# A change to a kernel

A Trainium2 kernel in Tile. Each change is traced through the code before it is run; then its result is given, and at the end why.

## The inputs

From the reference program:

~~~python
kernel_name = 'mk_flamingo_gated_d2_seqx_r4_77c49c'
~~~

The reference program's inputs, by name, type and shape:

~~~text
x: float32 [4, 512, 512]
ctx_2048: float32 [4, 512, 512]
mask_BxS2_bf1: bool [4, 512]
g_xattn: float32 [2]
g_ffn: float32 [2]
L0_ffn_w1: float32 [2048, 512]
L0_ffn_w2: float32 [512, 2048]
L1_xattn_Wq: float32 [512, 512]
L1_xattn_Wk: float32 [512, 128]
L1_xattn_Wv: float32 [512, 128]
L1_xattn_Wo: float32 [512, 512]
L1_ffn_router_w: float32 [8, 512]
L1_ffn_gate_w: float32 [8, 512, 352]
L1_ffn_up_w: float32 [8, 512, 352]
L1_ffn_down_w: float32 [8, 352, 512]
L1_ffn_s_gate_w: float32 [512, 704]
L1_ffn_s_gate_b: float32 [704]
L1_ffn_s_up_w: float32 [512, 704]
L1_ffn_s_up_b: float32 [704]
L1_ffn_s_down_w: float32 [704, 512]
L1_ffn_s_down_b: float32 [512]
~~~

## The kernel

This version passes the check below. Parts that the changes do not touch are left out, as marked.

~~~python
import math
from contextlib import ExitStack
import concourse.bass as bass
import concourse.tile as tile
from concourse import bass_isa, mybir
from concourse._compat import with_exitstack
from concourse.bass_types import dram_disjoint_views
from concourse.masks import make_identity
F32 = mybir.dt.float32
BF16 = mybir.dt.bfloat16
I32 = mybir.dt.int32
I16 = mybir.dt.int16
U8 = mybir.dt.uint8
AF = mybir.ActivationFunctionType
ALU = mybir.AluOpType
AX = mybir.AxisListType
PSUM = bass.MemoryType.PSUM
P = 128
B, S, D = 4, 512, 512
NT = B * S // P
TB = S // P
DC = D // P
INNER = 4 * D
IC = INNER // P
NH, NG, DH = 16, 4, 32
HPG = NH // NG
E, I = 8, 352
ICH = ((0, 128), (128, 128), (256, 96))
MT = 2 * B * S // P + E - 1
RW = D + 2
WR = 2 * DC * I + len(ICH) * D
SH = (3 * P, 2 * P + P // 2)
SWR = tuple(2 * DC * n + 3 * D for n in SH)
LN_EPS = 1e-5
FP8_MAX = 448.0
BIG = 1e30
# ... lines 37 to 59 left out
):
    nc = tc.nc
    const = ctx.enter_context(tc.tile_pool(name="const", bufs=1))
    small = ctx.enter_context(tc.tile_pool(name="small", bufs=4))
    ps_big = ctx.enter_context(tc.tile_pool(name="ps_big", bufs=3, space=PSUM))
    ps_acc = ctx.enter_context(tc.tile_pool(name="ps_acc", bufs=2, space=PSUM))
    def big(name):
        return ps_big.tile([P, 2, 512], F32, tag="big", name=name)
    def acc(name):
        return ps_acc.tile([P, 512], F32, tag="acc", name=name)
    ident = const.tile([P, P], F32, name="ident")
    make_identity(nc, ident)
    ones = const.tile([P, P], F32, name="ones")
    nc.gpsimd.memset(ones, 1.0)
    mhalf = const.tile([P, 4], F32, name="mhalf")
    nc.gpsimd.memset(mhalf, -0.5)
    x_sb = const.tile([P, NT, D], F32, name="x_sb")
    x_t = x.rearrange("(t p) d -> p t d", p=P)
    out_t = out[: B * S, :].rearrange("(t p) d -> p t d", p=P)
    gates = const.tile([P, 4], F32, name="gates")
    tg = const.tile([P, 4], F32, name="tg")
    moew = ctx.enter_context(tc.tile_pool(name="moew", bufs=1))
    def place(k, name, dtype=F32):
        n = SWR[0] if k == 0 else WR
        return moew.tile([P, n if dtype == F32 else 2 * n], dtype, tag=f"place_{k}", name=name)
    kv = place(0, "kv")
    kT = kv[:, : B * S].rearrange("p (b s) -> p b s", b=B)
    v_sb = kv[:, B * S : 2 * B * S].rearrange("p (t n) -> p t n", n=NG * DH)
    mk = const.tile([P, B, TB], F32, name="mk")
    mbias = const.tile([P, B, TB], F32, name="mbias")
    def layer_norm_stats(b, tag):
        t0 = b * TB
        mv = small.tile([P, TB, 2], F32, tag="mv", name=f"mv_{tag}_{t0}")
        for i in range(TB):
            st = small.tile([P, 6], F32, tag="st", name=f"st_{tag}_{t0 + i}")
            nc.vector.bn_stats(st, x_sb[:, t0 + i, :])
            nc.vector.bn_aggr(mv[:, i, :], st)
        ve = small.tile([P, TB], F32, tag="ve", name=f"ve_{tag}_{t0}")
        nc.vector.tensor_scalar_add(ve, mv[:, :, 1], LN_EPS)
        rstd = small.tile([P, TB], F32, tag="rstd", name=f"rstd_{tag}_{t0}")
        nc.gpsimd.tensor_tensor(rstd, ve, mhalf, ALU.pow)
        return mv, rstd
    def layer_norm(dst, t, i, mv, rstd):
        nc.vector.tensor_scalar(
            dst, x_sb[:, t, :], mv[:, i, 0:1], rstd[:, i : i + 1], ALU.subtract, ALU.mult
        )
    def fp8_round(y, e):
        nc.vector.tensor_scalar(
            e.bitcast(I32), y.bitcast(I32), 0x7F800000, None, ALU.bitwise_and
        )
        nc.vector.tensor_scalar(e, e, 2.0**-6, 1.5 * 2.0**20, ALU.max, ALU.mult)
        nc.vector.tensor_tensor(y, y, e, ALU.add)
        nc.vector.tensor_tensor(y, y, e, ALU.subtract)
    def split3(dst, src, rest):
        nc.scalar.copy(dst[:, 0, :], src)
        nc.vector.tensor_tensor(rest, src, dst[:, 0, :], ALU.subtract)
        nc.scalar.copy(dst[:, 1, :], rest)
        nc.vector.tensor_tensor(dst[:, 2, :], rest, dst[:, 1, :], ALU.subtract)
    row_tables = place(1, "row_tables", BF16)
    by_key, *by_query = (
        row_tables[:, n * NG * S : (n + 1) * NG * S].rearrange("p (g s) -> p g s", g=NG)
        for n in range(3)
    )
    pick = row_tables[:, 3 * NG * S : 3 * NG * S + B * P].rearrange("p (b q) -> p b q", b=B)
    def tables(pool):
        place_i = pool.tile([P, 1], I32, name="place_i")
        nc.gpsimd.iota(place_i, [[0, 1]], base=0, channel_multiplier=1)
        nc.vector.tensor_single_scalar(place_i, place_i, 31, ALU.bitwise_and)
        place = pool.tile([P, 1], F32, name="place")
        nc.vector.tensor_copy(place, place_i)
        base = pool.tile([P, 1], F32, name="base")
        for i in range(HPG):
            nc.gpsimd.memset(base[32 * i : 32 * i + 32, :], 2.0 ** (-0.5 * (i + 1)))
        def col(name):
            return pool.tile([P, 1], F32, name=name)
        part = [col(f"part_{r}") for r in range(3)]
        for r in range(3):
            nc.vector.tensor_scalar(part[r], place, float(r), None, ALU.is_equal)
        own = [col(f"own_{b}") for b in range(B)]
        for b in range(B):
            nc.vector.tensor_scalar(own[b], place, 3.0 + b, None, ALU.is_equal)
        no_mask, late = col("no_mask"), col("late")
        nc.vector.tensor_scalar(late, place, 3.0, None, ALU.is_ge)
        nc.vector.tensor_scalar(no_mask, place, 3.0 + B, None, ALU.is_ge)
        nc.vector.tensor_tensor(no_mask, no_mask, late, ALU.subtract)
        nc.vector.tensor_scalar_add(no_mask, no_mask, 1.0)
# ... lines 146 to 148 left out
        for n in range(2):
            nc.gpsimd.tensor_copy(
                by_query[n], no_mask.unsqueeze(2).to_broadcast([P, NG, S])
            )
        ali = pool.tile([P, S], F32, name="ali")
# ... lines 154 to 157 left out
        ali3 = pool.tile([P, 3, S], BF16, name="ali3")
        ali_rest = pool.tile([P, S], F32, name="ali_rest")
# ... lines 160 to 163 left out
        times = col("times")
        for g in range(NG):
            nc.vector.tensor_scalar(times, late, 1.0 - 4.0**-g, 4.0**-g, ALU.mult, ALU.add)
            nc.vector.tensor_scalar_mul(by_key[:, g, :], ali, times)
        mrow8 = pool.tile([B, S], U8, name="mrow8")
        nc.sync.dma_start(out=mrow8, in_=mask_row.rearrange("o b s -> (o b) s"))
        mrow = pool.tile([B, S], BF16, name="mrow")
        nc.vector.tensor_scalar(mrow, mrow8, -1.0, 2.0**100, ALU.add, ALU.mult)
        for i in range(HPG):
            o = 32 * i + 3
            nc.sync.dma_start(
                out=by_key[o : o + B, :, :], in_=mrow.unsqueeze(1).to_broadcast([B, NG, S])
            )
    with ExitStack() as l0:
        w12 = l0.enter_context(tc.tile_pool(name="w12", bufs=1))
        w1q = place(2, "w1q", BF16)[:, : DC * INNER]
        w2q = w12.tile([P, IC * D], BF16, name="w2q")
        wmean = w12.tile([P, 2], F32, name="wmean")
        with ExitStack() as ph:
            cpool = ph.enter_context(tc.tile_pool(name="cpool", bufs=3))
            apool = ph.enter_context(tc.tile_pool(name="apool", bufs=2))
            wkv = ph.enter_context(tc.tile_pool(name="wkv", bufs=1))
            bpool = ph.enter_context(tc.tile_pool(name="bpool", bufs=2))
            state = {}
            pin = tc.keep_in_program_order
            def load_batch(b):
                c = cpool.tile([P, DC, S], F32, tag="ctx", name=f"ctx_{b}")
                nc.sync.dma_start(out=c, in_=ctxT[b].rearrange("(c p) n -> p c n", p=P))
                state["ctx", b] = c
            def load_rows(b):
                nc.sync.dma_start(
                    out=x_sb[:, b * TB : (b + 1) * TB, :], in_=x_t[:, b * TB : (b + 1) * TB, :]
                )
# ... lines 197 to 201 left out
            wk_sb = wkv.tile([P, DC, NG * DH], F32, name="wk_sb")
            wv_sb = wkv.tile([P, DC, NG * DH], F32, name="wv_sb")
            nc.sync.dma_start(out=wk_sb, in_=wk.rearrange("(c p) n -> p c n", p=P))
            nc.sync.dma_start(out=wv_sb, in_=wv.rearrange("(c p) n -> p c n", p=P))
            mk8 = wkv.tile([P, B, TB], U8, name="mk8")
            nc.sync.dma_start(out=mk8, in_=mask_col)
            nc.vector.tensor_copy(mk, mk8)
            cnt_ps = acc("cnt_ps")
            nc.tensor.matmul(
                cnt_ps[:, : B * TB],
                lhsT=ones,
# ... lines 213 to 216 left out
            anyk = wkv.tile([P, B], F32, name="anyk")
# ... lines 218 to 225 left out
            def load_weight(stg, k, src):
                rows = src.shape[0] // (4 * P)
                for c in range(4):
                    w = stg.tile([P, 2048], F32, tag="stage", name=f"stage_{k}_{c}")
                    nc.sync.dma_start(
                        out=w.rearrange("p (a f) -> p a f", a=rows),
                        in_=src[c * rows * P : (c + 1) * rows * P, :].rearrange(
                            "(a p) f -> p a f", p=P
                        ),
                    )
                    state["stage", k, c] = w
                state["sums", k] = small.tile([P, 4], F32, tag="wsum", name=f"wsum_{k}")
            def weight_sum(k, c, dst):
                nc.scalar.activation(
                    dst[:, c * 2048 : (c + 1) * 2048],
                    state["stage", k, c],
                    AF.Abs,
                    accum_out=state["sums", k][:, c : c + 1],
                )
            def weight_mean(k):
                tot = small.tile([P, 1], F32, tag="wtot", name=f"wtot_{k}")
                nc.vector.tensor_reduce(tot, state["sums", k], AX.X, ALU.add)
                tot_ps = acc(f"tot_ps_{k}")
                nc.tensor.matmul(tot_ps[:, 0:1], lhsT=ones, rhs=tot, start=True, stop=True)
                nc.vector.tensor_scalar(
                    wmean[:, k : k + 1], tot_ps[:, 0:1], 1.0 / (INNER * D), 1e-5, ALU.mult, ALU.max
                )
                state["wscale", k] = small.tile([P, 1], F32, tag="wscale", name=f"wscale_{k}")
                nc.vector.reciprocal(state["wscale", k], wmean[:, k : k + 1])
            def weight_round(k, c, dst):
                w = dst[:, c * 2048 : (c + 1) * 2048]
                nc.scalar.mul(w.bitcast(I16), state["stage", k, c], state["wscale", k])
                nc.vector.tensor_scalar(w, w.bitcast(I16), -1.0, 1.0, ALU.max, ALU.min)
            def cross_context(b):
                c = state["ctx", b]
                k_ps = acc(f"k_ps_{b}")
                for dc in range(DC):
                    nc.tensor.matmul(
                        k_ps,
                        lhsT=wk_sb[:, dc, :],
# ... lines 266 to 272 left out
                for kc in range(TB):
                    for dc in range(DC):
                        nc.tensor.matmul(
                            v_ps[:, kc * P : (kc + 1) * P],
                            lhsT=c[:, dc, kc * P : (kc + 1) * P],
# ... lines 278 to 286 left out
                am = small.tile([P, 16], F32, tag="cam", name=f"cam_{b}", bufs=2)
                nc.vector.tensor_reduce(am, cb, AX.X, ALU.max, apply_absolute_value=True)
                safe = small.tile([P, 16], F32, tag="csafe", name=f"csafe_{b}", bufs=2)
                nc.gpsimd.partition_all_reduce(safe, am, P, bass_isa.ReduceOp.max)
                nc.vector.tensor_scalar_max(safe, safe, 1e-6)
                up = small.tile([P, 16], F32, tag="cup", name=f"cup_{b}", bufs=2)
# ... lines 293 to 296 left out
                for dc in range(DC):
                    ns = slice(dc * 4, dc * 4 + 4)
                    nc.vector.tensor_tensor(
                        cb[:, ns, :], cb[:, ns, :], up[:, ns].unsqueeze(2).to_broadcast([P, 4, P]),
                        ALU.mult,
                    )
                    e = apool.tile([P, 512], F32, tag="e", name=f"ce_{b}_{dc}")
# ... lines 304 to 307 left out
            def cross_stats(b):
                state["a", b] = layer_norm_stats(b, "a")
            def cross_rows(t):
                v = apool.tile([P, D], F32, tag="v", name=f"va_{t}", bufs=3)
                layer_norm(v, t, t % TB, *state["a", t // TB])
                vb = v.rearrange("p (c q) -> p c q", q=P)
                am = small.tile([P, DC], F32, tag="xam", name=f"xam_{t}")
                nc.vector.tensor_reduce(am, vb, AX.X, ALU.max, apply_absolute_value=True)
                nc.vector.tensor_scalar_max(am, am, 1e-4)
                up = small.tile([P, DC], F32, tag="xup", name=f"xup_{t}")
# ... lines 318 to 324 left out
                e = apool.tile([P, 512], F32, tag="e", name=f"xe_{t}")
# ... lines 326 to 329 left out
            def cross_product(t):
                v, cq = state.pop(("va", t)), state["ctx", t // TB]
                tp = acc(f"tpa_{t}")
                for dc in range(DC):
                    nc.tensor.transpose(
                        tp[:, dc * P : (dc + 1) * P], v[:, dc * P : (dc + 1) * P], ident
                    )
                vT = apool.tile([P, DC, P], F32, tag="vT", name=f"vTa_{t}")
                nc.scalar.copy(vT, tp.rearrange("p (c q) -> p c q", q=P))
                o_ps = big(f"oa_{t}")
                for dc in range(DC):
                    nc.tensor.matmul(
                        o_ps[:, 0, :],
                        lhsT=vT[:, dc, :],
                        rhs=cq[:, dc, :],
# ... lines 345 to 347 left out
                nc.vector.scalar_tensor_tensor(
                    x_sb[:, t, :], o_ps[:, 0, :], tg[:, 0:1], x_sb[:, t, :], ALU.mult, ALU.add
                )
            wout = w12.tile([P, 2], F32, name="wout")
            def scales_left(k):
                o = wout[:, k : k + 1]
                nc.vector.tensor_scalar_mul(o, wmean[:, k : k + 1], 1.0 / 127.0)
                if k == 1:
                    nc.vector.tensor_tensor(o, o, tg[:, 2:3], ALU.mult)
            def norm_scale(ss, n, times, width, tag):
                c = small.tile([P, TB], F32, tag="nc", name=f"nc_{tag}")
                nc.vector.tensor_scalar(
                    c[:, :n], ss, 1e-24 / times, times / width, ALU.max, ALU.mult
                )
                nc.gpsimd.tensor_tensor(c[:, :n], c[:, :n], mhalf[:, :n], ALU.pow)
                return c
            def row_stats(t):
                i = t % TB
                if i == 0:
                    state["mv"] = small.tile([P, TB, 2], F32, tag="mv", name=f"mv_b_{t}")
                mv = state["mv"]
                st = small.tile([P, 6], F32, tag="st", name=f"st_b_{t}")
# ... lines 370 to 373 left out
                ve = small.tile([P, TB], F32, tag="ve", name=f"ve_b_{t}")
                nc.vector.tensor_scalar_add(ve, mv[:, :, 1], LN_EPS)
                rstd = small.tile([P, TB], F32, tag="rstd", name=f"rstd_b_{t}")
                nc.gpsimd.tensor_tensor(rstd, ve, mhalf, ALU.pow)
                state["norm", t // TB] = mv, rstd
            def row_norm(t):
                b, i = divmod(t, TB)
                mv, rstd = state["norm", b]
                if i == 0:
                    state["am", b] = small.tile([P, TB], F32, tag="bam", name=f"bam_{b}")
                v = bpool.tile([P, D], F32, tag="vb", name=f"vb_{t}", bufs=6)
# ... lines 385 to 391 left out
                msq = small.tile([P, TB], F32, tag="msq", name=f"msq_{b}", bufs=2)
# ... lines 393 to 397 left out
                qs = small.tile([P, TB], F32, tag="nqs", name=f"nqs_x{b}", bufs=2)
# ... lines 399 to 402 left out
            def turn(dst, src):
                nc.sync.dma_start_transpose(out=dst, in_=src)
            def to_bf16(q):
                w = q.bitcast(BF16)
                nc.vector.tensor_scalar(w, q, -128.0, 127.0, ALU.max, ALU.min)
                return w
            def row_quant(t):
                b, i = divmod(t, TB)
                xq = bpool.tile([P, D], I16, tag="xq", name=f"xq_{t}")
                pin(nc.scalar.mul(xq, state.pop(("vb", t)), state["qs", b][:, i : i + 1]))
                xqT = bpool.tile([P, DC, P], I16, tag="xqT", name=f"xqT_{t}", bufs=3)
                turn(xqT, xq)
                state["xqT", t] = xqT
            def row_ready(t):
                state["xqT", t] = to_bf16(state["xqT", t])
            def hidden(t):
                xqT, osc = state.pop(("xqT", t)), state["am", t // TB][:, t % TB : t % TB + 1]
                h = state["hpool"].tile([P, INNER], F32, tag="h", name=f"h_{t}")
                for m in range(2):
                    h_ps = big(f"h_ps_{t}_{m}")
                    for n in range(2):
                        o = (2 * m + n) * 512
                        for dc in range(DC):
                            nc.tensor.matmul(
                                h_ps[:, n, :],
                                lhsT=xqT[:, dc, :],
# ... lines 429 to 442 left out
            def hidden_scales(t):
                h = state["h", t]
                hq = state["hpool"].tile([P, INNER], I16, tag="hq", name=f"hq_{t}")
                hss = small.tile([P, 1], F32, tag="hss", name=f"hss_{t}")
                pin(nc.scalar.activation(hq.bitcast(BF16), h, AF.Square, accum_out=hss))
                ham = small.tile([P, 1], F32, tag="ham", name=f"ham_{t}")
# ... lines 449 to 451 left out
                qs = small.tile([P, 1], F32, tag="hqs", name=f"hqs_{t}")
# ... lines 453 to 456 left out
            def hidden_quant(t):
                h, (hq, qs, osc) = state.pop(("h", t)), state.pop(("hq", t))
                pin(nc.scalar.mul(hq, h, qs))
                hqT = state["hpool"].tile([P, IC, P], I16, tag="hqT", name=f"hqT_{t}")
                turn(hqT, hq)
                state["hqT", t] = hqT, osc
            def down(t):
                hqT, osc = state.pop(("hqT", t))
                hqT = to_bf16(hqT)
                o_ps = acc(f"ob_{t}")
                for c in range(IC):
                    nc.tensor.matmul(
                        o_ps,
                        lhsT=hqT[:, c, :],
                        rhs=w2q[:, c * D : (c + 1) * D],
# ... lines 472 to 474 left out
                nc.vector.scalar_tensor_tensor(
                    x_sb[:, t, :], o_ps, osc, x_sb[:, t, :], ALU.mult, ALU.add
                )
            def at(t, *what):
                if 0 <= t < NT:
                    for f in what:
                        f(t)
            def go(pieces, n=1):
                for _ in range(n):
                    next(pieces, None)
            def step(s, between=()):
                rows = iter(())
# ... lines 487 to 497 left out
                if s % TB == 0:
                    at(s + 4, row_stats)
                    at(s + 5, row_stats)
                elif s % TB == 1:
                    at(s + 5, row_stats)
                    at(s + 6, row_stats)
                    at(s + 3, row_norm)
                    at(s + 4, row_norm)
                elif s % TB == 2:
                    at(s + 4, row_norm)
                    at(s + 5, row_norm)
                at(s + 2, row_quant)
                at(s + 1, row_ready)
            with ExitStack() as first:
                stg = first.enter_context(tc.tile_pool(name="stg", bufs=4))
                tmp = first.enter_context(tc.tile_pool(name="tmp", bufs=1))
# ... lines 514 to 524 left out
                def w(f, k, *cs):
                    return [lambda c=c: f(k, c, wd[k]) for c in cs]
                ctx1, ctx2 = cross_context(1), cross_context(2)
                step(-7)
                step(-6, [lambda: go(ctx1, 2)] + w(weight_sum, 0, 0, 1))
                step(-5, [lambda: go(ctx1, 2)] + w(weight_sum, 0, 2, 3))
                weight_mean(0)
                scales_left(0)
                step(-4, [lambda: go(ctx1, 3), lambda: cross_stats(1)] + w(weight_round, 0, 0, 1))
                load_weight(stg, 1, ws[1])
                step(-3, w(weight_round, 0, 2, 3) + w(weight_sum, 1, 0))
                load_batch(3)
                step(-2, [lambda: go(ctx2, 2)] + w(weight_sum, 1, 1, 2, 3))
                weight_mean(1)
                scales_left(1)
                step(-1, [lambda: go(ctx2, 2)] + w(weight_round, 1, 0, 1, 2, 3))
            hpool = ph.enter_context(tc.tile_pool(name="hpool", bufs=2))
            state["hpool"] = hpool
            step(0, [lambda: go(ctx2, 3), lambda: cross_stats(2)])
            ctx3 = cross_context(3)
            step(1)
            step(2, [lambda: go(ctx3, 3)])
            step(3, [lambda: go(ctx3, 2)])
            step(4, [lambda: go(ctx3, 2), lambda: cross_stats(3)])
            for s in range(5, NT + 2):
                step(s)
    with ExitStack() as ph:
        qk = ph.enter_context(tc.tile_pool(name="qk", bufs=2))
        npool = ph.enter_context(tc.tile_pool(name="npool", bufs=2))
        epool = ph.enter_context(tc.tile_pool(name="epool", bufs=3))
        one = ph.enter_context(tc.tile_pool(name="one", bufs=1))
        wqo = place(2, "wqo")
        wq_sb, wo_sb = (
            wqo[:, n * DC * D : (n + 1) * DC * D].rearrange("p (c n) -> p c n", c=DC)
            for n in range(2)
        )
        nc.sync.dma_start(out=wq_sb, in_=wq.rearrange("(c p) n -> p c n", p=P))
        nc.sync.dma_start(out=wo_sb, in_=wo.rearrange("(c p) n -> p c n", p=P))
        rt_sb = const.tile([P, DC, E], F32, name="rt_sb")
        nc.sync.dma_start(out=rt_sb, in_=routerT.rearrange("(c p) e -> p c e", p=P))
        sgb = const.tile([P, 2, 3], F32, name="sgb")
        sub = const.tile([P, 2, 3], F32, name="sub")
        nc.sync.dma_start(out=sgb, in_=s_gate_b)
        nc.sync.dma_start(out=sub, in_=s_up_b)
        dram = ctx.enter_context(tc.tile_pool(name="dram", bufs=1, space=bass.MemoryType.DRAM))
        slots = dram.tile([MT * P, RW], F32, name="slots")
        empty = row_tables[:, 3 * NG * S + B * P :][:, : 2 * RW].bitcast(F32)
        nc.gpsimd.memset(empty, 0.0)
        nc.gpsimd.iota(
            empty[:, D : D + 1].bitcast(I32), [[0, 1]], base=B * S, channel_multiplier=1
        )
        def clear_slots(j0, j1):
            if j0 < j1:
                nc.sync.dma_start(
                    out=slots[j0 * P : j1 * P, :].rearrange("(j p) d -> p j d", p=P),
                    in_=empty.unsqueeze(1).to_broadcast([P, j1 - j0, RW]),
                )
        before = const.tile([P, P], BF16, name="before")
        nc.gpsimd.memset(before, 1.0)
        nc.gpsimd.affine_select(
            before, before, [[1, P]], ALU.is_gt, 0.0, base=0, channel_multiplier=-1
        )
        ones_h = const.tile([P, P], BF16, name="ones_h")
        nc.gpsimd.memset(ones_h, 1.0)
        state = {}
        def keys(b):
            k4 = qk.tile([P, NG, S], F32, tag="k4", name=f"k4_{b}")
            for i in range(HPG):
                for g in range(NG):
                    nc.sync.dma_start(
                        out=k4[32 * i : 32 * i + 32, g, :], in_=kT[32 * g : 32 * g + 32, b, :]
                    )
            state["k4", b] = k4
        def rows(b):
            mv, rstd = layer_norm_stats(b, "c")
            xnT = one.tile([P, DC, S], F32, tag="xnT", name=f"xnT_{b}")
            for i in range(TB):
                t = b * TB + i
                v = npool.tile([P, D], F32, tag="v", name=f"vc_{t}")
                layer_norm(v, t, i, mv, rstd)
                tp = big(f"tpc_{t}")
                for dc in range(DC):
                    nc.tensor.transpose(
                        tp[:, 0, dc * P : (dc + 1) * P], v[:, dc * P : (dc + 1) * P], ident
                    )
                nc.scalar.copy(
                    xnT[:, :, i * P : (i + 1) * P], tp[:, 0, :].rearrange("p (c q) -> p c q", q=P)
                )
            state["xnT", b] = xnT
            state["qT", b] = qk.tile([P, NG, S], F32, tag="qT", name=f"qT_{b}")
        def queries(b, g, dc):
            if dc == 0:
                state["q_ps"] = acc(f"q_ps_{b}_{g}")
            q_ps = state["q_ps"]
            nc.tensor.matmul(
                q_ps,
                lhsT=wq_sb[:, dc, g * P : (g + 1) * P],
                rhs=state["xnT", b][:, dc, :],
                start=dc == 0,
                stop=dc == DC - 1,
            )
            if dc == DC - 1:
                nc.scalar.mul(state["qT", b][:, g, :], q_ps, DH**-0.5)
        def scores(name, lhs_row, rhs_row, lhs, rhs):
            sc = [big(f"{name}_{j}") for j in range(2)]
            for own, (left, right) in enumerate(((lhs_row, rhs_row), (lhs, rhs))):
                for i in range(HPG):
                    nc.tensor.matmul(
                        sc[i // 2][:, i % 2, :],
                        lhsT=left(i),
                        rhs=right(i),
                        start=own == 0,
                        stop=own == 1,
                    )
            return sc
        def maxima(b, g, i):
            qT, k4 = state["qT", b], state["k4", b]
            if i == 0:
                state["nmax", b, g] = npool.tile([P, TB, HPG], F32, tag="nmax", name=f"nmax_{b}_{g}")
            nmax = state["nmax", b, g]
            sc = scores(
                f"s1_{b}_{g}_{i}",
                lambda h: pick[32 * h : 32 * h + 3 + B, b, :],
                lambda h: by_key[32 * h : 32 * h + 3 + B, g, :],
                lambda h: qT[32 * h : 32 * h + 32, g, i * P : (i + 1) * P],
                lambda h: k4[32 * h : 32 * h + 32, g, :],
            )
            for j in range(2):
                nc.vector.tensor_reduce(
                    nmax[:, i, 2 * j : 2 * j + 2], sc[j], AX.X, ALU.max, negate=True
                )
        def turn_maxima(b, g):
            nmax = state.pop(("nmax", b, g))
            tp = big(f"tpm_{b}_{g}")
            for i in range(TB):
                nc.tensor.transpose(tp[:HPG, 0, i * P : (i + 1) * P], nmax[:, i, :], ident)
            neg3 = npool.tile([HPG, 3, S], BF16, tag="neg3", name=f"neg3_{b}_{g}")
            split3(neg3, tp[:HPG, 0, :], tp[:HPG, 1, :])
            for i in range(HPG):
                nc.sync.dma_start(
                    out=by_query[b % 2][32 * i + 3 + B : 32 * i + 6 + B, g, :], in_=neg3[i : i + 1, :, :]
                )
        def weigh(b, g, kc, ex):
            if kc == 0:
                state["av"] = acc(f"av_{b}_{g}")
            av = state["av"]
            for i in range(HPG):
                nc.tensor.matmul(
                    av[32 * i : 32 * i + 32, :],
                    lhsT=v_sb[:, b * TB + kc, g * DH : (g + 1) * DH],
                    rhs=ex[:, i, :],
                    start=kc == 0,
                    stop=kc == TB - 1,
                )
            if kc == TB - 1:
                if g == 0:
                    state["attnT", b] = one.tile(
                        [P, NG, S], F32, tag="attnT", name=f"attnT_{b}", bufs=2
                    )
                nc.scalar.copy(state["attnT", b][:, g, :], av)
        def add_up(b, g, kc, ex):
            if kc == 0:
                state["part"] = ex
                return
            part = epool.tile([P, HPG, S], F32, tag="part", name=f"part_{b}_{g}_{kc}", bufs=2)
            for j in range(2):
                hs = slice(2 * j, 2 * j + 2)
                nc.gpsimd.tensor_tensor(part[:, hs, :], state["part"][:, hs, :], ex[:, hs, :], ALU.add)
            state["part"] = part
            if kc == TB - 1:
                state["sum"] = b, g, part
        def sums():
            b, g, part = state.pop("sum")
            sm = acc(f"sm_{b}_{g}")
            for i in range(HPG):
                nc.tensor.matmul(
                    sm[32 * i : 32 * i + 32, :], lhsT=ones[:, :DH], rhs=part[:, i, :],
                    start=True, stop=True,
                )
            state["rec", b, g] = npool.tile([P, S], F32, tag="rec", name=f"rec_{b}_{g}")
            nc.scalar.copy(state["rec", b, g], sm)
        def divide(b, g, u):
            at = state["attnT", b][:, g, u * P : (u + 1) * P]
            r = state["rec", b, g][:, u * P : (u + 1) * P]
            tc.keep_in_program_order(nc.vector.reciprocal(r, r))
            nc.gpsimd.tensor_tensor(at, at, r, ALU.mult)
        def weights(b, g, kc):
            qT, k4, qr = state["qT", b], state["k4", b], by_query[b % 2]
            ks = slice(kc * P, (kc + 1) * P)
            sc = scores(
                f"s2_{b}_{g}_{kc}",
                lambda h: by_key[32 * h : 32 * h + 6 + B, g, ks],
                lambda h: qr[32 * h : 32 * h + 6 + B, g, :],
                lambda h: k4[32 * h : 32 * h + 32, g, ks],
                lambda h: qT[32 * h : 32 * h + 32, g, :],
            )
            ex = epool.tile([P, HPG, S], F32, tag="ex", name=f"ex_{b}_{g}_{kc}", bufs=4)
            for j in range(2):
                nc.scalar.activation(
                    ex[:, 2 * j : 2 * j + 2, :],
                    sc[j],
                    AF.Exp,
                    bias=mbias[:, b, kc : kc + 1],
                    scale=mk[:, b, kc : kc + 1],
                )
            return b, g, kc, ex
        def project(b, i, g):
            t = b * TB + i
            if g == 0:
                state["o_ps"] = acc(f"oc_{t}")
            o_ps = state["o_ps"]
            nc.tensor.matmul(
                o_ps,
                lhsT=state["attnT", b][:, g, i * P : (i + 1) * P],
                rhs=wo_sb[:, g, :],
                start=g == 0,
                stop=g == NG - 1,
            )
            if g == NG - 1:
                nc.vector.scalar_tensor_tensor(
                    x_sb[:, t, :], o_ps, tg[:, 1:2], x_sb[:, t, :], ALU.mult, ALU.add
                )
        groups = [(b, g) for b in range(B) for g in range(NG)]
        keys(0)
        rows(0)
        for dc in range(DC):
            queries(0, 0, dc)
        pend = None
        for n in range(len(groups) + 7):
            nxt = groups[n + 1] if n + 1 < len(groups) else None
            out_tile = divmod(n - 7, NG) if n >= 7 else None
            for u in range(TB):
                if n < len(groups):
                    maxima(*groups[n], u)
                if 0 <= n - 4 < len(groups):
                    divide(*groups[n - 4], u)
                if pend:
                    weigh(*pend)
                if u == 2 and "sum" in state:
                    sums()
                if u < 2 and nxt:
                    queries(*nxt, 2 * u)
                if u == 3 and out_tile:
                    project(*out_tile, 1)
                pend = None
                if 0 <= n - 2 < len(groups):
                    pend = weights(*groups[n - 2], u)
                    add_up(*pend)
                if u < 2 and nxt:
                    queries(*nxt, 2 * u + 1)
                if u >= 2 and out_tile:
                    for g in ((0,), (2, 3))[u - 2]:
                        project(*out_tile, g)
            if n < len(groups):
                turn_maxima(*groups[n])
                clear_slots(min(3 * n, MT), min(3 * n + 3, MT))
                b, g = groups[n]
                if g == 1 and b + 1 < B:
                    keys(b + 1)
                if g == 2 and b + 1 < B:
                    rows(b + 1)
    dpool = ctx.enter_context(tc.tile_pool(name="dpool", bufs=1))
    fpool = ctx.enter_context(tc.tile_pool(name="fpool", bufs=2))
    vx = dpool.tile([P, NT, RW], F32, name="vx")
    for t in range(NT):
        nc.gpsimd.iota(
            vx[:, t, D : D + 1].bitcast(I32), [[0, 1]], base=t * P, channel_multiplier=1
        )
    places = [place(k, f"w_{k}") for k in range(3)]
    sdb = dpool.tile([P, D], F32, name="sdb")
    nc.sync.dma_start(out=sdb, in_=s_down_b.partition_broadcast(P))
    nc.vector.tensor_scalar_mul(sdb, sdb, tg[:, 3:4])
    tile_no = dpool.tile([1, MT, E], F32, name="tile_no")
    nc.gpsimd.iota(
        tile_no,
        [[1, MT], [0, E]],
        base=0,
        channel_multiplier=0,
        allow_small_or_imprecise_dtypes=True,
    )
    def load_weights(src, k, **how):
        w = places[k][:, :WR]
        nc.sync.dma_start(out=w, in_=src, **how)
        gw = w[:, : DC * I].rearrange("p (c i) -> p c i", c=DC)
        uw = w[:, DC * I : 2 * DC * I].rearrange("p (c i) -> p c i", c=DC)
        dw = w[:, 2 * DC * I :].rearrange("p (c d) -> p c d", c=len(ICH))
        return gw, uw, dw
    def load_shared(n):
        ni = SH[n]
        w = places[n][:, : SWR[n]]
        nc.sync.dma_start(out=w, in_=s_w[n, :, : SWR[n]])
        gw = w[:, : DC * ni].rearrange("p (c i) -> p c i", c=DC)
        uw = w[:, DC * ni : 2 * DC * ni].rearrange("p (c i) -> p c i", c=DC)
        return gw, uw, w[:, 2 * DC * ni :].rearrange("p (c d) -> p c d", c=3)
    shared_w = [load_shared(n) for n in range(2)]
    xnT = dpool.tile([P, DC, NT * P], F32, name="xnT_d")
    prob = dpool.tile([P, NT, E], F32, name="prob")
    def normed(b):
        mv, rstd = layer_norm_stats(b, "d")
        lg = acc(f"lg_{b}")
        for i in range(TB):
            t = b * TB + i
            v = vx[:, t, :D]
            layer_norm(v, t, i, mv, rstd)
            tp = big(f"tpd_{t}")
            for dc in range(DC):
                nc.tensor.transpose(
                    tp[:, 0, dc * P : (dc + 1) * P], v[:, dc * P : (dc + 1) * P], ident
                )
            nc.scalar.copy(
                xnT[:, :, t * P : (t + 1) * P], tp[:, 0, :].rearrange("p (c q) -> p c q", q=P)
            )
            for dc in range(DC):
                nc.tensor.matmul(
                    lg[:, i * E : (i + 1) * E],
                    lhsT=xnT[:, dc, t * P : (t + 1) * P],
                    rhs=rt_sb[:, dc, :],
                    start=dc == 0,
# ... lines 843 to 848 left out
    def gate_up(gu, n, c, h, tag):
        sg = fpool.tile([P, S], F32, tag="row", name=f"sg_{tag}", bufs=5)
        nc.scalar.activation(sg, gu[:, 0, :], AF.Silu, bias=sgb[:, n, c : c + 1])
        nc.vector.scalar_tensor_tensor(
            h, gu[:, 1, :], sub[:, n, c : c + 1], sg, ALU.add, ALU.mult
        )
    def shared_hidden(n, b, h, chunks):
        gw, uw, _ = shared_w[n]
        for c in range(chunks):
            gu = big(f"gu_{n}_{b}_{c}")
            for m, w in enumerate((gw, uw)):
                for dc in range(DC):
                    nc.tensor.matmul(
                        gu[:, m, :],
                        lhsT=w[:, dc, c * P : (c + 1) * P],
                        rhs=xnT[:, dc, b * S : (b + 1) * S],
                        start=dc == 0,
                        stop=dc == DC - 1,
                    )
            gate_up(gu, n, c, h[:, c, :], f"{n}_{b}_{c}")
    def shared_halves(b, h):
        gw, uw, _ = shared_w[1]
        gu = big(f"gu_h_{b}")
        for m, w in enumerate((gw, uw)):
            for dc in range(DC):
                for k in range(2):
                    nc.tensor.matmul(
                        gu[64 * k : 64 * k + 64, m, :],
                        lhsT=w[:, dc, 2 * P :],
                        rhs=xnT[:, dc, (b + k) * S : (b + k + 1) * S],
                        start=dc == 0,
                        stop=dc == DC - 1,
                    )
        gate_up(gu, 1, 2, h, f"h_{b}")
    def hidden_rows(name):
        return fpool.tile([P, 3, S], F32, tag="h", name=name, bufs=3)
    def shared_down(b, h):
        dw = shared_w[0][2]
        for i in range(TB):
            t = b * TB + i
            o_ps = acc(f"od_0_{t}")
            for c in range(3):
                nc.tensor.matmul(
                    o_ps,
                    lhsT=h[:, c, i * P : (i + 1) * P],
                    rhs=dw[:, c, :],
# ... lines 895 to 897 left out
            nc.vector.scalar_tensor_tensor(
                x_sb[:, t, :], o_ps, tg[:, 3:4], x_sb[:, t, :], ALU.mult, ALU.add
            )
    def shared_down_two(b, h):
        dw = shared_w[1][2]
        for i in range(TB):
            cols = slice(i * P, (i + 1) * P)
            o_ps = big(f"od_1_{b}_{i}")
            for k in range(2):
                nc.tensor.matmul(
                    o_ps[:, k, :],
                    lhsT=h[0][64 * k : 64 * k + 64, 2, cols],
                    rhs=dw[64 * k : 64 * k + 64, 2, :],
                    start=True,
                    stop=False,
                )
            for k in range(2):
                t = (b + k) * TB + i
                for c in range(2):
                    nc.tensor.matmul(
                        o_ps[:, k, :],
                        lhsT=h[k][:, c, cols],
                        rhs=dw[:, c, :],
                        start=False,
                        stop=c == 1,
                    )
                nc.vector.scalar_tensor_tensor(
                    x_sb[:, t, :], o_ps[:, k, :], tg[:, 3:4], x_sb[:, t, :], ALU.mult, ALU.add
                )
                nc.sync.dma_start(out=out_t[:, t, :], in_=x_sb[:, t, :])
    normed(0)
    pend = None
    for b in range(B):
        h = hidden_rows(f"hd_0_{b}")
        shared_hidden(0, b, h, 3)
        if b + 1 < B:
            normed(b + 1)
        if pend is not None:
            shared_down(*pend)
        pend = (b, h)
    def rt(name, last=E, dtype=F32):
        return dpool.tile([P, NT, last], dtype, name=name)
    def bc(a):
        return a.to_broadcast([P, NT, E])
# ... lines 942 to 953 left out
    for n in range(2):
# ... lines 955 to 961 left out
        if n == 0:
            nc.vector.scalar_tensor_tensor(prob, h, -2.0, prob, ALU.mult, ALU.add)
        hot.append(h)
        mx.append(m)
    taken = rt("taken", dtype=BF16)
    nc.vector.tensor_tensor(taken, hot[0], hot[1], ALU.add)
# ... lines 968 to 970 left out
    for k in range(NT):
        nc.tensor.matmul(
            pos[:, k * E :],
            lhsT=before if k == 0 else ones_h,
# ... lines 975 to 978 left out
    for t in range(NT):
        nc.tensor.matmul(
            pos_ps[:, 1, :E],
            lhsT=ones_h,
# ... lines 983 to 986 left out
    n_i = dpool.tile([P, E], I32, name="n_i")
    n_f = dpool.tile([P, E + 1], F32, name="n_f")
# ... lines 989 to 995 left out
    of_f = dpool.tile([1, MT, E], F32, name="of_f")
    of_s = dpool.tile([1, MT], F32, name="of_s")
    of_i = dpool.tile([1, MT], I32, name="of_i")
# ... lines 999 to 1003 left out
    same = dpool.tile([1, MT], F32, name="same")
# ... lines 1005 to 1008 left out
    used_i = dpool.tile([1, 1], I32, name="used_i")
    nc.vector.tensor_copy(used_i, n_f[0:1, E : E + 1])
    used = nc.values_load(used_i, min_val=0, max_val=MT)
    slot = rt("slot")
    first = dpool.tile([P, E], F32, name="first")
# ... lines 1014 to 1021 left out
    for n in range(2):
# ... lines 1023 to 1026 left out
        nc.vector.tensor_copy(g_i, g_f)
        go.append(g_i)
    nc.vector.tensor_tensor(top, mx[0], mx[1], ALU.add)
    nc.vector.reciprocal(top, top)
    nc.vector.tensor_scalar_mul(top, top, tg[:, 3:4])
    ways = dram_disjoint_views(slots, 2 * NT)
    for n in range(2):
        nc.gpsimd.tensor_tensor(vx[:, :, D + 1 : D + 2], mx[n], top, ALU.mult)
        for t in range(NT):
            nc.gpsimd.indirect_dma_start(
                out=ways[n * NT + t],
                out_offset=bass.IndirectOffsetOnAxis(ap=go[n][:, t, :], axis=0),
                in_=vx[:, t, :],
                in_offset=None,
                bounds_check=MT * P - 1,
                oob_is_err=False,
            )
    row_i = dpool.tile([P, MT, 2], F32, name="row_i")
# ... lines 1045 to 1050 left out
    for b in range(0, B, 2):
        h = [hidden_rows(f"hd_1_{b}")]
        shared_hidden(1, b, h[0], 2)
        shared_halves(b, h[0][:, 2, :])
        down(*pend)
        h.append(hidden_rows(f"hd_1_{b + 1}"))
        shared_hidden(1, b + 1, h[1], 2)
        down, pend = shared_down_two, (b, h)
    down(*pend)
    def slot_rows(j):
        xr = fpool.tile([P, D], F32, tag="xr", name=f"xr_{j}", bufs=3)
# ... lines 1062 to 1067 left out
        for dc in range(DC):
            nc.tensor.transpose(
                tp[:, dc * P : (dc + 1) * P], xr[:, dc * P : (dc + 1) * P], ident
            )
        xT = fpool.tile([P, DC, P], F32, tag="xT", name=f"xT_{j}")
        nc.scalar.copy(xT, tp.rearrange("p (c q) -> p c q", q=P))
        return xT, w
    def slot_hidden(j, xT, w):
        gw, uw, dw = w
        gu = big(f"gue_{j}")
        for dc in range(DC):
            for m, wt in enumerate((gw, uw)):
                nc.tensor.matmul(
                    gu[:, m, :I],
                    lhsT=xT[:, dc, :],
# ... lines 1083 to 1086 left out
        sg = fpool.tile([P, I], F32, tag="sge", name=f"sge_{j}", bufs=1)
        nc.scalar.activation(sg, gu[:, 0, :I], AF.Silu)
        h = fpool.tile([P, I], F32, tag="he", name=f"he_{j}", bufs=1)
# ... lines 1090 to 1093 left out
    def slot_turn(j, h, dw):
        tp = acc(f"tph_e_{j}")
        for c, (i0, ni) in enumerate(ICH):
            nc.tensor.transpose(tp[:ni, c * P : (c + 1) * P], h[:, i0 : i0 + ni], ident)
        hT = fpool.tile([P, len(ICH), P], F32, tag="hT", name=f"hT_{j}")
        nc.vector.tensor_copy(hT[:, :2, :], tp[:, : 2 * P].rearrange("p (c q) -> p c q", q=P))
        nc.vector.tensor_copy(hT[:96, 2, :], tp[:96, 2 * P : 3 * P])
        return hT
    def slot_down(j, hT, dw):
        o_ps = big(f"oe_{j}")
        for c, (_, ni) in enumerate(ICH):
            nc.tensor.matmul(
                o_ps[:, 0, :],
                lhsT=hT[:ni, c, :],
                rhs=dw[:ni, c, :],
# ... lines 1109 to 1111 left out
        y = fpool.tile([P, D], F32, tag="row", name=f"ye_{j}", bufs=5)
        nc.scalar.copy(y, o_ps[:, 0, :])
        added = nc.gpsimd.indirect_dma_start(
            out=out,
            out_offset=bass.IndirectOffsetOnAxis(ap=row_i[:, j, 0:1].bitcast(I32), axis=0),
            in_=y,
            in_offset=None,
            bounds_check=B * S + P - 1,
            oob_is_err=True,
            compute_op=ALU.add,
        )
        if adds:
            tc.add_manual_dep(
# ... lines 1125 to 1128 left out
            )
        adds.append(added)
    def slot_tiles(j0, j1):
        adds.clear()
        rows = slot_rows(j0)
        pend = None
        for j in range(j0, j1):
            got = slot_hidden(j, *rows)
            if pend is not None:
                hT = slot_turn(j - 1, *pend)
            if j + 1 < j1:
                rows = slot_rows(j + 1)
            if pend is not None:
                slot_down(j - 1, hT, *pend[1:])
            pend = got
        slot_down(j1 - 1, slot_turn(j1 - 1, *pend), *pend[1:])
    adds = []
    slot_tiles(0, MT - 3)
    with tc.If(used > MT - 3):
        slot_tiles(MT - 3, MT)
_INS = [
# ... lines 1150 to 1155 left out
    def by_partition(bias):
        return np.concatenate([bias, bias[-64:]]).reshape(2, 3, P).transpose(2, 0, 1)
    def by_row(gate, up, down):
        n = len(gate)
        full = np.zeros((n, len(ICH) * P, D), down.dtype)
        full[:, :I] = down
        parts = [w.reshape(n, -1, P, w.shape[2]).transpose(0, 2, 1, 3) for w in (gate, up, full)]
        return np.concatenate([w.reshape(n, P, -1) for w in parts], axis=2)
    def shared_rows(gate, up, down):
        down = np.concatenate([down, down[-64:]])
        parts = np.zeros((2, P, SWR[0]), down.dtype)
        i0 = 0
        for n, ni in enumerate(SH):
            w = [gate[:, i0 : i0 + ni], up[:, i0 : i0 + ni], down[n * 3 * P : (n + 1) * 3 * P]]
            w = [v.reshape(-1, P, v.shape[1]).transpose(1, 0, 2).reshape(P, -1) for v in w]
            parts[n, :, : SWR[n]] = np.concatenate(w, axis=1)
            i0 += ni
        return parts
# ... lines 1174 to 1195 left out
def kernel(**inputs):
    import concourse.bacc as bacc
    from concourse.bass_utils import run_bass_kernel_spmd
    nc = bacc.Bacc("TRN2", target_bir_lowering=False, num_devices=1)
    arrays, args = {}, []
    for name, a in _layout(inputs).items():
        arrays[f"in_{name}_dram"] = a
        dt = mybir.dt.from_np(a.dtype)
        args.append(nc.dram_tensor(f"in_{name}_dram", a.shape, dt, kind="ExternalInput").ap())
    args.append(nc.dram_tensor("out_dram", (B * S + P, D), F32, kind="ExternalOutput").ap())
    with tile.TileContext(nc) as tc:
        flamingo_kernel(tc, *args)
    r = run_bass_kernel_spmd(nc, [arrays], core_ids=[0])
    return r.results[0]["out_dram"][: B * S].reshape(B, S, D)
~~~

## The check

Each version is built for the chip and then run in the instruction-level simulator with its race detector on. The run must end, and the outputs must be finite and agree with the reference within bounds. A version can fail by a data race, a semaphore race, a deadlock, NaN or inf, wrong values, a read of memory that it has not written, or a refusal by the build. The simulator fills memory that was never written with NaN and refuses most reads of bytes that still belong to an earlier tile. Tile gives a tile its slot at its first write; tiles of one tag take their slots in the order in which the code first writes them, while other ready work may be reordered; a deadlock over slots is found when the kernel is built.

## Change 1, to the kernel above

~~~diff
--- before.py
+++ after.py
@@ -612,24 +612,28 @@
                 )
             state["xnT", b] = xnT
             state["qT", b] = qk.tile([P, NG, S], F32, tag="qT", name=f"qT_{b}")
-        def queries(b, g, dc):
+        WHOLE, LOW, HIGH = slice(0, S), slice(0, S // 2), slice(S // 2, S)
+        def product(*args, **how):
+            tc.keep_in_program_order(nc.tensor.matmul(*args, **how))
+        def queries(b, g, dc, cols=WHOLE):
             if dc == 0:
                 state["q_ps"] = acc(f"q_ps_{b}_{g}")
             q_ps = state["q_ps"]
-            nc.tensor.matmul(
-                q_ps,
+            last = dc == DC - 1 and cols.stop == S
+            product(
+                q_ps[:, cols],
                 lhsT=wq_sb[:, dc, g * P : (g + 1) * P],
-                rhs=state["xnT", b][:, dc, :],
+                rhs=state["xnT", b][:, dc, cols],
                 start=dc == 0,
-                stop=dc == DC - 1,
-            )
-            if dc == DC - 1:
+                stop=last,
+            )
+            if last:
                 nc.scalar.mul(state["qT", b][:, g, :], q_ps, DH**-0.5)
         def scores(name, lhs_row, rhs_row, lhs, rhs):
             sc = [big(f"{name}_{j}") for j in range(2)]
             for own, (left, right) in enumerate(((lhs_row, rhs_row), (lhs, rhs))):
                 for i in range(HPG):
-                    nc.tensor.matmul(
+                    product(
                         sc[i // 2][:, i % 2, :],
                         lhsT=left(i),
                         rhs=right(i),
@@ -669,7 +673,7 @@
                 state["av"] = acc(f"av_{b}_{g}")
             av = state["av"]
             for i in range(HPG):
-                nc.tensor.matmul(
+                product(
                     av[32 * i : 32 * i + 32, :],
                     lhsT=v_sb[:, b * TB + kc, g * DH : (g + 1) * DH],
                     rhs=ex[:, i, :],
@@ -697,7 +701,7 @@
             b, g, part = state.pop("sum")
             sm = acc(f"sm_{b}_{g}")
             for i in range(HPG):
-                nc.tensor.matmul(
+                product(
                     sm[32 * i : 32 * i + 32, :], lhsT=ones[:, :DH], rhs=part[:, i, :],
                     start=True, stop=True,
                 )
@@ -728,19 +732,20 @@
                     scale=mk[:, b, kc : kc + 1],
                 )
             return b, g, kc, ex
-        def project(b, i, g):
+        def project(b, i, g, cols=WHOLE):
             t = b * TB + i
             if g == 0:
                 state["o_ps"] = acc(f"oc_{t}")
             o_ps = state["o_ps"]
-            nc.tensor.matmul(
-                o_ps,
+            last = g == NG - 1 and cols.stop == D
+            product(
+                o_ps[:, cols],
                 lhsT=state["attnT", b][:, g, i * P : (i + 1) * P],
-                rhs=wo_sb[:, g, :],
+                rhs=wo_sb[:, g, cols],
                 start=g == 0,
-                stop=g == NG - 1,
-            )
-            if g == NG - 1:
+                stop=last,
+            )
+            if last:
                 nc.vector.scalar_tensor_tensor(
                     x_sb[:, t, :], o_ps, tg[:, 1:2], x_sb[:, t, :], ALU.mult, ALU.add
                 )
@@ -753,28 +758,46 @@
         for n in range(len(groups) + 7):
             nxt = groups[n + 1] if n + 1 < len(groups) else None
             out_tile = divmod(n - 7, NG) if n >= 7 else None
+            ask, give = [], []
+            if nxt:
+                ask = [(lambda cols, dc=dc: queries(*nxt, dc, cols)) for dc in range(DC)]
+            if out_tile:
+                give = [(lambda cols, g=g: project(*out_tile, g, cols)) for g in range(NG)]
+            ahead, behind = [[] for _ in range(TB)], [[] for _ in range(TB)]
+            def halves(u, whole, half):
+                ahead[u] += [(whole, WHOLE), (half, LOW)]
+                behind[u].append((half, HIGH))
+            summed = 2
+            if give:
+                if ask:
+                    halves(0, *ask[:2])
+                    halves(1, *ask[2:])
+                ahead[2] += [(f, WHOLE) for f in give[:2]]
+                halves(3, *give[2:])
+            elif ask:
+                ahead[0].append((ask[0], WHOLE))
+                halves(1, *ask[1:3])
+                ahead[2].append((ask[3], WHOLE))
+                summed = 3
             for u in range(TB):
                 if n < len(groups):
                     maxima(*groups[n], u)
                 if 0 <= n - 4 < len(groups):
                     divide(*groups[n - 4], u)
-                if pend:
-                    weigh(*pend)
-                if u == 2 and "sum" in state:
+                for f, cols in ahead[u]:
+                    f(cols)
+                if u == 3 == summed and "sum" in state:
                     sums()
-                if u < 2 and nxt:
-                    queries(*nxt, 2 * u)
-                if u == 3 and out_tile:
-                    project(*out_tile, 1)
-                pend = None
+                last, pend = pend, None
                 if 0 <= n - 2 < len(groups):
                     pend = weights(*groups[n - 2], u)
                     add_up(*pend)
-                if u < 2 and nxt:
-                    queries(*nxt, 2 * u + 1)
-                if u >= 2 and out_tile:
-                    for g in ((0,), (2, 3))[u - 2]:
-                        project(*out_tile, g)
+                if last:
+                    weigh(*last)
+                if u == 2 == summed and "sum" in state:
+                    sums()
+                for f, cols in behind[u]:
+                    f(cols)
             if n < len(groups):
                 turn_maxima(*groups[n])
                 clear_slots(min(3 * n, MT), min(3 * n + 3, MT))
~~~

### Trace

**Step 1. The hunks in order.**
- `queries`: new `cols=WHOLE`. The matmul writes `q_ps[:, cols]`, with `start=dc == 0` and `stop=last`. `product` wraps `nc.tensor.matmul` in `tc.keep_in_program_order`. Touches tag "acc" in `ps_acc`.
- `scores`: calls `product`; tag "big".
- `weigh`: calls `product`; `av`, tag "acc".
- `sums`: calls `product`; `sm`, tag "acc".
- `project`: gains `cols`; `o_ps`, tag "acc"; the final add follows `last`.
- Main loop: builds `ask`, `give`, `ahead`, `behind`, `summed`. The order inside a trip becomes `maxima`, `divide`, `ahead[u]`, `sums` (if `summed` is 3), `weights`/`add_up`, `weigh(last)`, `sums` (if `summed` is 2), `behind[u]`.

**Step 2. Names and closures.** Do the lambdas bind wrong values? `dc=dc` and `g=g` are defaults, and `f(cols)` fills the first parameter. `nxt` and `out_tile` are read late, but all calls occur within the same `n`. `halves` is redefined for each `n` and uses that trip's lists. `last` in the loop holds the old `pend`, while `last` in `queries` and `project` is local. This closes.

**Step 3. Half-width matmuls and the accumulate bits.** A `start` on a half would clear the bits of the whole 2 KiB bank, as the Trainium skill's PSUM page states. Which pieces are split?
- With `give` and `ask`, `halves(0, *ask[:2])` gives dc 0 WHOLE and dc 1 split; `halves(1, *ask[2:])` gives dc 2 WHOLE and dc 3 split.
- With `ask` only: dc 0 WHOLE, dc 1 WHOLE, dc 2 split, dc 3 WHOLE.
- With `give`: g 0, 1 and 2 WHOLE, g 3 split.

Index 0 is always WHOLE, so `start` covers all 512 columns once, and each later half adds onto bits already set. Each half covers 256 columns, 0–255 then 256–511, and none is counted twice. `last` needs `cols.stop == S`, which holds for HIGH (512) and WHOLE but not LOW (256), so evacuation comes after both halves. The low half never carries `stop`; the same page says that flag has no observable effect on trn2. The arithmetic closes.

**Step 4. PSUM space.** `ps_big` holds 3 × 4 KiB = 12 KiB and `ps_acc` holds 2 × 2 KiB = 4 KiB. The sum is 16 KiB, all of PSUM per partition. There are therefore exactly two "acc" slots, shared by `q_ps`, `av`, `sm` and `o_ps`. The reordered loop has to keep at most two open between first write and last read, especially now that these matmuls are pinned.

**Step 5. Early trips, n = 3 (`ask` only, `summed = 3`).**
- u=0: `av` of group 0 is open from n=2, u=1. `ahead[0]` opens `q_ps` (two open). `weigh(last)` with kc=3 finishes `av`, and the copy frees it.
- u=1: dc 1 WHOLE and dc 2 LOW run. `weigh` kc=0 opens the `av` of group 1 (two open). dc 2 HIGH follows.
- u=2: dc 3 finishes `q_ps`; `nc.scalar.mul` frees it. One open.
- u=3: `sums()` opens `sm` beside `av`. Two open, and `sm` is finished by its own four matmuls and the copy.

No third tile arises. This part closes for n = 3 to 6.

**Step 6. First trip with `give`, n = 7.** `out_tile = divmod(0, 4) = (0, 0)`, and `nxt` is group 8. `give` is non-empty, so the first branch runs and `summed` stays 2.
- u=0: the `av` of group 4 is open, awaiting kc=3. `ask[0]` opens `q_ps_2_0` (two open). `weigh` kc=3 closes the `av`.
- u=1: dc 2 WHOLE and dc 3 LOW. `weigh` kc=0 opens `av_1_1` (group 5; two open). dc 3 HIGH closes `q_ps_2_0`. One open.
- u=2: `ahead[2] += [(f, WHOLE) for f in give[:2]]` runs `project` g=0 and g=1, and g=0 executes `state["o_ps"] = acc(f"oc_{t}")`. Open: `av_1_1`, `oc_0`. Then `weights` runs, and `weigh` kc=1. Then `if u == 2 == summed and "sum" in state` is reached.

Is "sum" present? `add_up` set it at kc=3 of group 4, in n=6, u=3, and nothing popped it since. `sums()` therefore asks for `sm_1_0`, a third "acc" tile.

**Step 7. Can either open tile be released before `sm_1_0` is written?**
- `oc_0` is released after `scalar_tensor_tensor`, which needs g=2, g=3 LOW and g=3 HIGH. Those come from `halves(3, *give[2:])`, at u=3, after `sums()` in code order.
- `av_1_1` is released after `nc.scalar.copy` at kc=3, which needs `weigh` kc=2 (n=7, u=3) and kc=3 (n=8, u=0). Both are later in code.

Could the scheduler run those matmuls ahead of `sm`? Every one of them goes through `product`, that is `tc.keep_in_program_order(nc.tensor.matmul(...))`, and so do the four `sm` matmuls. The later matmuls must stay behind the `sm` ones on TensorE, and the `sm` ones cannot begin without a slot. The cycle is: `sm_1_0` needs a slot; a slot needs the finish of `oc_0` or `av_1_1`; those matmuls are held behind `sm_1_0`.

In the old order `sums()` at u=2 came before the first `project(..., 0)`, so `sm` opened next to `av` alone, and those matmuls were not pinned. Both protections are removed for trips with `give`.

**Step 8. Does it recur, or depend on timing?** A middle trip, n = 10, has the same three tiles at u=2: the `av` of group 8, `oc_3` and the `sm` of group 7. The trip n = 17 still has the `av` of group 15 and the `sm` of group 14. No engine timing enters, because all the edges are static.

**Step 9. Remaining places, briefly.**
- `project` (0,0) at n=7, u=2 reads columns 0–127 of `attnT`; `divide` of group 3 with u=0 ran at n=7, u=0. Tile tracks that dependency. It closes.
- `ex` has four slots. The new order writes one `ex` before the previous `weigh`, so the one being weighed, the new one and the first of `part` fit. It closes.
- `big` has three slots. Each `scores` takes two, freed by reduces or exps that need no later matmul. It closes.
- `weigh(last)` after `weights` reads the previous `ex`, whose tuple is kept in `last`. It closes.

**Step 10. Weighing.** The one fault is the third open "acc" tile at n=7, u=2, with two slots and pinned matmuls. It is certain on every schedule if `keep_in_program_order` does what its name says. The expected outcome is a slot deadlock, found when the kernel is built. Accumulation flags and closures give no earlier failure.

Verdict before the run: it deadlocks (chance of passing: 5 in 100).

### Result

The version deadlocked.

~~~text
DeadlockException: Deadlock detected!
Tile w_0_5451 (needed by I-5459, InstDMACopy from kernel.py::838) is waiting for a slot of tag 'place_0' of pool 'moew' (bufs=1); all of that tag's slots are held by kv_82.
Tile w_1_5452 (needed by I-5460, InstDMACopy from kernel.py::838) is waiting for a slot of tag 'place_1' of pool 'moew' (bufs=1); all of that tag's slots are held by row_tables_85.
Tile k4_3_4062 (needed by I-4063, InstDMACopy from kernel.py::594) is waiting for a slot of tag 'k4' of pool 'qk' (bufs=2); all of that tag's slots are held by k4_1_2608, k4_2_3309.
Tile vc_14_4286 (needed by I-4287, InstTensorScalarPtr from kernel.py::103) is waiting for a slot of tag 'v' of pool 'npool' (bufs=2); all of that tag's slots are held by vc_12_4270, vc_13_4278.
Tile part_1_1_2_3649 (needed by I-3650, InstTensorTensor from kernel.py::696) is waiting for a slot of tag 'part' of pool 'epool' (bufs=2); all of that tag's slots are held by part_1_0_3_3469, part_1_1_1_3609.
Tile sm_1_0_3656 (needed by I-3657, InstMatmult from kernel.py::617) is waiting for a slot of tag 'acc' of pool 'ps_acc' (bufs=2); all of that tag's slots are held by av_1_1_3612, oc_0_3633.
If the tiles on a line above must be live at the same time, raise bufs= for their tag or give some of them another tag.
  line 1229, in kernel: with tile.TileContext(nc) as tc:
~~~

## Trying a fix

Steps 6 and 7 found this fault: sm_1_0_3656 waits on tag 'acc' (bufs=2), held by av_1_1_3612 and oc_0_3633. One repair is to open `o_ps` only after `sums()`. Putting `give[:2]` in `behind[2]` does that for every trip with `give`, keeping the pins and halves.

~~~diff
--- before.py
+++ after.py
@@ -773,5 +773,5 @@
                     halves(0, *ask[:2])
                     halves(1, *ask[2:])
-                ahead[2] += [(f, WHOLE) for f in give[:2]]
+                behind[2] += [(f, WHOLE) for f in give[:2]]
                 halves(3, *give[2:])
             elif ask:
~~~

At u=2 `q_ps` is closed, so `sm` opens beside `av` alone. Its four matmuls and the copy free a slot before `project` g=0 opens `oc`. At u=3 g=2 and both halves of g=3 close `oc` before the next `q_ps`, so the count stays at two. The waiting `part` tile gets its slot once `sm` is computed. The remaining risk is a second fault in trips after n=7, which the first one hid. Chance of passing: 86 in 100.

The patched version passed the check.

The run confirms that opening `o_ps` after `sums()` removes the deadlock, and no second fault showed in the trips after n=7; the patched version was not run on a chip. It cures the fault and leaves the pins, the half-width products and the rest of the reorder in place. It gives up one part: at u=2 in trips with `give`, `ahead[2]` is empty, so no product stands between those of `maxima` and those of `weights` any more; both `project` calls come in `behind[2]`.

## Why change 1 failed

The deciding rule is that tiles of one tag that are open together may not outnumber its `bufs` when the products that would release them are held behind the one that waits. The count comes from the loop and `ps_acc`; the hold comes from `product`, by the name of `tc.keep_in_program_order`, whose body is not printed. Before the change, `sums()` at u=2 came ahead of the `project` call that opened `o_ps`, and these products were not pinned.

On a chip. The build stops while the instructions are being ordered, so no program exists and nothing reaches a chip.

The trace in hindsight. The verdict before the run was right, and for the real cause. Step 6 decided it by counting the open tiles at n=7, u=2, and Step 7 closed the cycle through the pinned products. Step 7 rested on the name `keep_in_program_order`; Step 10 marked that condition, and the result supports it. The patched version keeps the pins and moves only the first two `project` calls of a trip, the first of which opens `o_ps`, and it passes, which fits the count in Step 6.

To carry over. When a change pins matmuls in program order and moves where accumulators begin, list for each loop trip the tiles of each tag that are open between first write and last read, and compare the count with `bufs`. Include the first trip in which another user of the tag joins.
